# A change to a kernel

A Trainium2 kernel in raw Bass for eight cores. Each change is traced through the code before it is run; then its result is given, and at the end why.

## The kernel

This version passes the check below. Parts that the changes do not touch are left out, as marked.

~~~python
import math
import numpy as np
import ml_dtypes
import concourse.bass as bass
import concourse.mybir as mybir
from concourse.bass_utils import run_bass_kernel_spmd
F32 = mybir.dt.float32
BF16 = mybir.dt.bfloat16
I32 = mybir.dt.int32
AF = mybir.ActivationFunctionType
ALU = mybir.AluOpType
AX = mybir.AxisListType
S = 2048
DM = 2048
H = 16
NOPE = 128
RD = 64
VD = 128
QL = 768
KVL = 512
HID = 5632
NQ = 1024
NT = 16
SCALE = float(1.0 / math.sqrt(192.0))
LN_EPS = 1e-5
RMS_EPS = 1e-6
# ... lines 27 to 40 stand in the diff
C_LO = float(np.float64(2 * np.pi) - np.float64(C_HI) - np.float64(np.float32(C_MID)))
INV2PI = float(1.0 / (2 * np.pi))
LOG1E4_32 = float(np.log(10000.0) / 32.0)
class Count:
# ... lines 45 to 48 left out
    def up(self, *key, by=1):
        self.n += by
        self.table[(self.name,) + key] = self.n
        return self.h, by
    def dma(self, *key):
        return self.up(*key, by=16)
    def also(self, *key):
        self.table[(self.name,) + key] = self.n
    def at(self, *key):
        return self.h, self.table.get((self.name,) + key, 1)
    def now(self):
        return self.h, self.n
class Alloc:
# ... lines 62 to 72 left out
    def sb(self, name, shape, dt, side=None):
        return self.put(name, self.nc.sbuf_tensor("%s__%d" % (name, self.k), shape, dt, side=side))
    def ps(self, name, shape, dt=F32):
        return self.put(name, self.nc.psum_tensor("%s__%d" % (name, self.k), shape, dt))
    def free(self, *names):
        for name in sorted(names, key=lambda n: -self.order[n]):
            self.guards.pop(name).__exit__(None, None, None)
            self.order.pop(name)
class Mem:
    pass
def dram(nc):
    d = Mem()
    def inp(name, shape, dt=F32):
        return nc.dram_tensor(name, shape, dt, kind="ExternalInput").ap()
# ... lines 87 to 98 left out
    d.w_o = inp("w_o", [H * VD, DM])
# ... lines 100 to 104 left out
    d.s_down_b = inp("s_down_b", [128, DM])
    d.y_out = nc.dram_tensor("y", [NQ, DM], F32, kind="ExternalOutput").ap()
    d.x1_scr = nc.dram_tensor("x1_scr", [NQ, DM], F32, kind="Internal").ap()
    return d
def memory(nc):
    al, m = Alloc(nc), Mem()
# ... lines 111 to 118 stand in the diff
    m.epsln = sb("epsln", [128, 1], F32)
    m.epsrms = sb("epsrms", [128, 1], F32)
    m.sgate_c = sb("sgate_c", [128, NH], F32)
    m.sup_c = sb("sup_c", [128, NH], F32)
    m.pos = sb("pos", [128, NT], F32)
    m.second = sb("second", [128, 1], F32)
    m.invf = sb("invf", [128, 32], F32)
    m.invfr = sb("invfr", [128, 32], F32)
    m.st = [sb("st%d" % i, [128, 32], F32) for i in range(3)]
    m.st2 = [sb("st2%d" % i, [128, 32], F32) for i in range(2)]
    m.rs = [sb("rs%d" % i, [128, 8], F32) for i in range(2)]
# ... lines 130 to 145 stand in the diff
    m.cqT = at("cqT", [128, 6, NQ], BF16, 84)
    m.cos = at("cos", [128, NT, 32], F32, 96)
    m.sin = at("sin", [128, NT, 32], F32, 98)
    m.wcq = at("wcq", [128, 16, QL], BF16, 100)
    m.wq = [at("wq%d" % i, [128, 6, 1024], BF16, 100 + 12 * i) for i in range(3)]
    m.wuv = at("wuv", [128, 4, H * VD], BF16, 124)
    m.h = [at("h%d" % i, [128, DM], BF16, 164 + 4 * i) for i in range(2)]
    m.hT = [at("hT%d" % i, [128, 16, 128], BF16, 172 + 4 * i) for i in range(2)]
    m.gkv = at("gkv", [128, KVL], F32, 198)
    m.wkvr = at("wkvr", [128, 16, KVL + RD], BF16, 180)
    m.qa = at("qa", [128, 32, 32], F32, 152)
    m.qb = at("qb", [128, 32, 32], F32, 156)
    m.qr = [at("qr%d" % i, [128, H, 2, 32], BF16, 160 + 2 * i) for i in range(2)]
    m.qrs = [at("qrs%d" % i, [128, H, RD], BF16, 164 + 2 * i) for i in range(2)]
# ... lines 160 to 172 stand in the diff
    m.h2 = [at("h2%d" % i, [128, DM], BF16, (80, 196)[i]) for i in range(2)]
    m.gate = [at("gate%d" % i, [128, NQ], BF16, 80 + 2 * i) for i in range(2)]
    m.h2T = at("h2T", [128, 16, NQ], BF16, 84)
    m.ring = [at("ring%d" % i, [128, 2048], BF16, 116 + 4 * i if i < 5 else 192) for i in range(RING)]
    m.act = [at("act%d" % i, [128, NQ], BF16, 2 * i if i < 32 else 136 + 2 * (i - 32)) for i in range(NH)]
    m.sdbc = at("sdbc", [128, DM], F32, 160)
# ... lines 179 to 181 left out
    m.ps_v = [ps("ps_v%d" % i, [128, 512]) for i in range(2)]
    m.ps_cq = ps("ps_cq", [128, 1024])
    m.ps_t = ps("ps_t", [128, 8, 128], BF16)
    al.free("ps_t", "ps_cq", "ps_v1", "ps_v0", "ps_kv", "ps_h")
    m.ps_nq = ps("ps_nq", [128, 1024])
    m.ps_q = [ps("ps_q%d" % i, [128, 512]) for i in range(2)]
    m.ps_qp = ps("ps_qp", [128, 32, 32])
    m.ps_qt = ps("ps_qt", [64, 16, 128], BF16)
    al.free("ps_qt", "ps_qp")
# ... lines 191 to 201 stand in the diff
    m.ps_gate, m.ps_up = [], []
    for i in range(2):
        m.ps_gate.append(ps("ps_gate%d" % i, [128, 1024]))
        m.ps_up.append(ps("ps_up%d" % i, [128, 1024]))
    al.free("ps_gate0", "ps_gate1", "ps_up0", "ps_up1")
    m.ps_y = [ps("ps_y%d" % i, [128, 512]) for i in range(8)]
# ... lines 208 to 224 left out
        self.wo_in = [c("wo_in%d" % i) for i in range(16)]
# ... lines 226 to 239 left out
def head_of(u):
    return u // UNITS
def slot_of(u):
    return 0 if u % UNITS < 8 else 1
def block_of(u):
    return u % UNITS if u % UNITS < 8 else u % UNITS - 8
def first_of(u):
    return u % UNITS in (0, 8)
def last_of(u):
    return u % UNITS in (7, UNITS - 1)
def pass_of(u):
    return 2 * head_of(u) + slot_of(u)
def is_masked(u):
    return slot_of(u) == 0 or block_of(u) >= 8
# ... lines 254 to 266 stand in the diff
        e.dma_start(out=m.x[x_slot(n)][:, :], in_=src[(n % 8) * 128:(n % 8 + 1) * 128, :]).then_inc(*s.x_in[x_slot(n)].dma(n))
    rows(0)
    e.dma_start(out=m.pos[:, :], in_=d.pos).then_inc(*s.pos_in.dma("positions"))
    rows(1)
    e.dma_start(out=m.gkv[:, :], in_=d.g_kv_b).then_inc(*s.gkv_in.dma("g kv"))
    for n in range(2, NT):
# ... lines 273 to 277 left out
        if n == 5:
            for out_t, in_t in ((m.second[:, :], d.second), (m.gq[:, :], d.g_q_b),
                                (m.sgate_c[:, :], d.s_gate_t), (m.sup_c[:, :], d.s_up_t)):
                e.dma_start(out=out_t, in_=in_t).then_inc(*s.small.dma("constants"))
    for h in range(H):
        e.wait_ge(*s.dve.at("bound", h))
        e.dma_start(out=m.qpe[64:65, h, :], in_=m.bnd[h:h + 1, :]).then_inc(*s.bound_in.dma(h))
    sync_second(e, d, m, s)
def gpsimd_program(e, d, m, s):
# ... lines 287 to 293 left out
    for i in range(4):
        e.dma_start(out=m.wkvr[:, 4 * i:4 * i + 4, :], in_=d.w_kvr[:, 4 * i:4 * i + 4, :]).then_inc(*s.wkvr_in[i].dma("kvr"))
    e.wait_ge(*s.pe.at("kv", 0))
    for i in range(4):
        e.dma_start(out=m.wcq[:, 4 * i:4 * i + 4, :], in_=d.w_cq[:, 4 * i:4 * i + 4, :]).then_inc(*s.wcq_in[i].dma("cq"))
    e.wait_ge(*s.pe.at("kv", 5))
    e.dma_start(out=m.wuv[:, :, :], in_=d.w_uv).then_inc(*s.wuv_in.dma("uv"))
    e.wait_ge(*s.pe.at("projected", NT - 1))
    e.dma_start(out=m.wq[0][:, :, :], in_=d.w_uq_pe).then_inc(*s.wq_in[0].dma("pe"))
# ... lines 303 to 308 stand in the diff
        b = t % 2
        e.wait_ge(*s.dve.at("q products", t))
        if t >= 2:
            e.wait_ge(*s.pe.at("q turned", t - 2))
            e.wait_ge(*s.act.at("q pe squares", t - 2))
        e.tensor_tensor(m.qr[b][:, :, 0, :], qa[:, :, 0, :], qb[:, :, 1, :], ALU.subtract).then_inc(*pool.up("q lower", t))
        e.tensor_tensor(m.qr[b][:, :, 1, :], qa[:, :, 1, :], qb[:, :, 0, :], ALU.add).then_inc(*pool.up("q rotated", t))
# ... lines 316 to 348 stand in the diff
    def turn(n):
        t.wait_ge(*s.act.at("h", n))
        if n == 0:
# ... lines 352 to 355 left out
        for c in range(16):
            i = t.transpose(m.ps_h[:, c, :], m.h[n % 2][:, c * 128:(c + 1) * 128], m.iden[:, :])
            if c in (7, 15):
                i.then_inc(*pe.up("turned", n, c // 8))
# ... lines 360 to 384 left out
    def turn_kv(n):
# ... lines 386 to 389 left out
        elif n:
            t.wait_ge(*s.act.at("kvT", n - 1))
# ... lines 392 to 400 left out
    def values(pair, part):
# ... lines 402 to 404 left out
        kc = 2 * pair + part
        for hg in range(4):
# ... lines 407 to 438 left out
    def rotated_part(n):
        if n:
            t.wait_ge(*s.dve.at("q products", n - 1))
        else:
            t.wait_ge(*s.wq_in[0].at("pe"))
            t.wait_ge(*s.dve.at("cqT", NT - 1))
# ... lines 445 to 449 left out
                             m.wq[0][:, c, half * 512:(half + 1) * 512], start=(c == 0), stop=(c == 5))
        i.then_inc(*pe.up("q pe", n))
    def turn_queries(n):
        t.wait_ge(*s.pool.at("q rotated", n))
        if n:
            t.wait_ge(*s.act.at("q pe", n - 1))
        rows = m.qr[n % 2][:, :, :, :].rearrange("p h two f -> p h (two f)")
        for h in range(H):
            i = t.transpose(m.ps_qt[:, h, :], rows[:, h, :], m.iden[:, :])
        i.then_inc(*pe.up("q turned", n))
    def query_head(h):
        if h % 8 == 0:
            t.wait_ge(*s.wq_in[1 + h // 8].at("no", h // 8))
        for n in range(2):
            j = 2 * h + n
            if h < 8:
                if h:
                    t.wait_ge(*(s.act if n else s.dve).at("q", j - 2))
                elif n:
                    t.wait_ge(*s.dve.at("v", 62))
            elif h < 10:
                if h == 8:
                    t.wait_ge(*(s.act if n else s.dve).at("q", j - 2))
                else:
                    t.wait_ge(*s.dve.at("q products", 7))
            else:
                t.wait_ge(*(s.act if n else s.dve).at("q", j - 4))
            for c in range(6):
                i = t.matmul(m.ps_q[n if h < 8 else j % 4][:, :], m.wq[1 + h // 8][:, c, (h % 8) * 128:(h % 8 + 1) * 128],
                             m.cqT[:, c, n * 512:(n + 1) * 512], start=(c == 0), stop=(c == 5))
            i.then_inc(*pe.up("q", j))
# ... lines 481 to 498 stand in the diff
            t.wait_ge(*s.wuk_in[g % 2].at(g))
        for c in range(4):
            i = t.matmul(out, m.wuk[g % 2][:, c, (h % 4) * 128:(h % 4 + 1) * 128], m.kvT[:, c, n * 512:(n + 1) * 512],
# ... lines 502 to 534 stand in the diff
            if i % UNITS == 0:
# ... lines 536 to 543 stand in the diff
                     m.qpe[:, h, sl * 512 + a0:(sl + 1) * 512], start=False, stop=True).then_inc(*pe.up("scores", i))
# ... lines 545 to 577 stand in the diff
    v.memset(m.kpe[64:65, :], 1.0).then_inc(*dve.up("ones row"))
    after()
    v.memset(m.pick[:, 15:16], 1.0).then_inc(*dve.up("pick"))
    v.wait_ge(*s.pool.at("iota mask"))
    v.tensor_scalar(m.iden[:, :], m.idif[:, :], 0.0, None, ALU.is_equal).then_inc(*dve.up("identity"))
    v.wait_ge(*s.act.at("freq"))
    v.wait_ge(*s.pos_in.at("positions"))
    for n in range(NT):
        v.tensor_scalar(m.ta[:, n, :], m.invf[:, :], m.pos[:, n:n + 1], None, ALU.mult).then_inc(*dve.up("angle"))
    after()
    v.tensor_scalar(m.tk[:, :, :], m.ta[:, :, :], INV2PI, None, ALU.mult).then_inc(*dve.up("turns"))
# ... lines 589 to 592 left out
    for part in (C_HI, C_MID, C_LO):
        after()
        v.tensor_scalar(m.t1[:, :, :], m.tk[:, :, :], part, None, ALU.mult).then_inc(*dve.up("part"))
# ... lines 596 to 599 left out
    def stats(n):
# ... lines 601 to 609 left out
        v.reciprocal(st[:, 27:28], st[:, 26:27]).then_inc(*dve.up("rdev", n))
        after()
        v.tensor_scalar(st[:, 28:29], st[:, 24:25], st[:, 27:28], -1.0, ALU.mult, ALU.mult).then_inc(*dve.up("shift", n))
    def turned_left(n):
        v.wait_ge(*s.pe.at("turned", n, 0))
# ... lines 615 to 617 left out
    def kv_rows(n):
        rs = m.rs[n % 2]
        v.wait_ge(*s.act.at("kv dev", n))
        v.reciprocal(rs[:, 4:5], rs[:, 2:3]).then_inc(*dve.up("kv rdev", n))
        after()
        if n >= 2:
            v.wait_ge(*s.pe.at("kv turned", n - 2))
        v.scalar_tensor_tensor(m.kvn[n % 2][:, 0:KVL], kv_bank(m, n)[:, :], rs[:, 4:5], m.gkv[:, :],
                               ALU.mult, ALU.mult).then_inc(*dve.up("kv", n))
    def rotate_key(n):
        v.wait_ge(*(s.act.at("cq dev", n) if n >= 8 else s.pe.at("projected", n)))
        kr = m.ps_cq[:, QL:QL + RD].rearrange("p (two f) -> p two f", two=2)
        v.tensor_tensor(m.ra[:, 0:2, :], kr, m.cos[:, n, :].unsqueeze(1).to_broadcast([128, 2, 32]), ALU.mult).then_inc(*dve.up("k cos", n))
        v.tensor_tensor(m.ra[:, 2:4, :], kr, m.sin[:, n, :].unsqueeze(1).to_broadcast([128, 2, 32]), ALU.mult).then_inc(*dve.up("k sin", n))
        after()
        v.tensor_sub(m.kvn[n % 2][:, KVL:KVL + 32], m.ra[:, 0, :], m.ra[:, 3, :]).then_inc(*dve.up("k lower", n))
        v.tensor_add(m.kvn[n % 2][:, KVL + 32:KVL + 64], m.ra[:, 1, :], m.ra[:, 2, :]).then_inc(*dve.up("k rotated", n))
    def cq_rows(n):
        rs = m.rs[n % 2]
        v.reciprocal(rs[:, 5:6], rs[:, 3:4]).then_inc(*dve.up("cq rdev", n))
        after()
        if n >= 10:
            v.wait_ge(*s.pe.at("cq turned", n - 2))
        v.scalar_tensor_tensor(m.cqn[n % 2][:, :], m.ps_cq[:, 0:QL], rs[:, 5:6], m.gq[:, :],
                               ALU.mult, ALU.mult).then_inc(*dve.up("cq", n))
    def cq_columns(n):
        v.wait_ge(*s.pe.at("cq turned", n))
        v.tensor_copy(m.cqT[:, :, (n - 8) * 128:(n - 7) * 128], m.ps_t[:, 0:6, :]).then_inc(*dve.up("cqT", n))
# ... lines 646 to 652 stand in the diff
    v.wait_ge(*s.gkv_in.at("g kv"))
    v.wait_ge(*s.act.at("trig"))
    v.tensor_mul(m.tk[:, :, :], m.tk[:, :, :], m.t2[:, :, :]).then_inc(*dve.up("half sine"))
    after()
    v.tensor_scalar(m.tk[:, :, :], m.tk[:, :, :], 2.0, None, ALU.mult).then_inc(*dve.up("sine 2"))
    v.tensor_scalar(m.t2[:, :, :], m.t1[:, :, :], -2.0, 1.0, ALU.mult, ALU.add).then_inc(*dve.up("cosine 2"))
# ... lines 659 to 663 left out
    v.tensor_scalar(m.sin[:, :, :], m.t1[:, :, :], 2.0, None, ALU.mult).then_inc(*dve.up("sin"))
    v.tensor_scalar(m.cos[:, :, :], m.t2[:, :, :], -2.0, 1.0, ALU.mult, ALU.add).then_inc(*dve.up("cos"))
    for n in range(8):
# ... lines 667 to 672 left out
        if n == 7:
            v.wait_ge(*s.small.at("constants"))
            v.tensor_scalar(m.mask[64:128, :], m.mdif[64:128, :], 0.0, m.second[64:128, 0:1], ALU.mult, ALU.add).then_inc(*dve.up("mask"))
# ... lines 676 to 702 left out
    def query_sums(n):
        v.wait_ge(*s.act.at("q pe squares", n))
        v.reduce_sum(m.qsf[:, n % 2, :], m.qrs[n % 2][:, :, :], AX.X).then_inc(*dve.up("q pe sums of", n))
        after()
        v.tensor_copy(m.qs[:, n, :], m.qsf[:, n % 2, :]).then_inc(*dve.up("q pe sums", n))
# ... lines 708 to 713 stand in the diff
            v.wait_ge(*s.pool.at("q rotated", n - 1))
        v.tensor_tensor(m.qa[:, :, :], m.ps_qp[:, :, :], m.cos[:, 8 + n, :].unsqueeze(1).to_broadcast([128, 32, 32]),
                        ALU.mult).then_inc(*dve.up("q cos", n))
        v.tensor_tensor(m.qb[:, :, :], m.ps_qp[:, :, :], m.sin[:, 8 + n, :].unsqueeze(1).to_broadcast([128, 32, 32]),
                        ALU.mult).then_inc(*dve.up("q products", n))
# ... lines 719 to 730 stand in the diff
    def bound(h):
        k2, z, r, w = m.kmx[:, 16:17], m.kmx[:, 17:18], m.kmx[:, 18:19], m.kmx[:, 19:20]
# ... lines 733 to 738 stand in the diff
        after()
        v.scalar_tensor_tensor(w, k2, r, z, ALU.mult, ALU.add).then_inc(*dve.up("root", h))
# ... lines 741 to 776 stand in the diff
    copy(m.kvT[:, :, c0:c0 + 256].rearrange("p c (b k) -> p c b k", b=2)[:, :, :, off:off + 64],
         m.ps_t[:, 0:4, :].rearrange("p c (b k) -> p c b k", b=2)).then_inc(*count.up("kvT rows", n))
    copy(m.kpe[0:64, c0:c0 + 256].rearrange("p (b k) -> p b k", b=2)[:, :, off:off + 64],
         m.ps_t[0:64, 4, :].rearrange("p (b k) -> p b k", b=2)).then_inc(*count.up("kvT", n))
def scalar_program(a, d, m, s):
    act = s.act
    def after():
        a.wait_ge(*act.now())
# ... lines 785 to 788 left out
    def deviation(n):
        st = m.st[n % 3]
        a.wait_ge(*s.dve.at("var", n))
        a.activation(st[:, 26:27], st[:, 25:26], AF.Sqrt, bias=m.epsln[:, 0:1]).then_inc(*act.up("dev", n))
    def normalise(n):
        st = m.st[n % 3]
        a.wait_ge(*s.dve.at("shift", n))
        if n >= 2:
            a.wait_ge(*s.pe.at("turned", n - 2, 1))
        a.activation(m.h[n % 2][:, :], m.x[x_slot(n)][:, :], AF.Identity, bias=st[:, 28:29], scale=st[:, 27:28]).then_inc(*act.up("h", n))
    def turned_right(n):
        a.wait_ge(*s.pe.at("turned", n, 1))
        if n >= 2:
            a.wait_ge(*s.pe.at("projected", n - 2))
        a.activation(m.hT[n % 2][:, 8:16, :], m.ps_h[:, 8:16, :], AF.Copy).then_inc(*act.up("hT", n))
    def copy(out, in_):
        return a.activation(out, in_, AF.Copy)
    def kv_root(n):
        rs = m.rs[n % 2]
        a.wait_ge(*s.pe.at("kv", n))
        if n >= 2:
            a.wait_ge(*s.pe.at("kv turned", n - 2))
        a.activation(m.kvn[n % 2][:, 0:KVL], kv_bank(m, n)[:, :], AF.Square, accum_out=rs[:, 0:1]).then_inc(*act.up("kv squares", n))
        after()
        a.activation(rs[:, 2:3], rs[:, 0:1], AF.Sqrt, scale=1.0 / KVL, bias=m.epsrms[:, 0:1]).then_inc(*act.up("kv dev", n))
    def cq_root(n):
        rs = m.rs[n % 2]
        a.wait_ge(*s.pe.at("projected", n))
        if n >= 10:
            a.wait_ge(*s.pe.at("cq turned", n - 2))
        a.activation(m.cqn[n % 2][:, :], m.ps_cq[:, 0:QL], AF.Square, accum_out=rs[:, 1:2]).then_inc(*act.up("cq squares", n))
        after()
        a.activation(rs[:, 3:4], rs[:, 1:2], AF.Sqrt, scale=1.0 / QL, bias=m.epsrms[:, 0:1]).then_inc(*act.up("cq dev", n))
# ... lines 822 to 828 stand in the diff
    deviation(1)
    normalise(1)
    a.wait_ge(*s.dve.at("sine squared"))
    a.activation(m.t2[:, :, :], m.t1[:, :, :], AF.Sqrt, bias=1.0, scale=-1.0).then_inc(*act.up("trig"))
# ... lines 833 to 840 left out
    for n in range(8, NT):
# ... lines 842 to 851 left out
        if n + 2 < NT:
            normalise(n + 2)
        cq_root(n)
        if n >= 10:
            value_rows(j + 5)
# ... lines 857 to 862 stand in the diff
            a.wait_ge(*s.dve.at("q pe sums", n - 2))
        a.activation(m.qrs[n % 2][:, :, :], m.qr[n % 2][:, :, :, :].rearrange("p h two f -> p h (two f)"),
# ... lines 865 to 870 stand in the diff
        a.activation(m.q[:, h, 512:1024], m.ps_q[1 if h < 8 else (2 * h + 1) % 4][:, :], AF.Copy).then_inc(*act.up("q", 2 * h + 1))
        for n in (1, 0):
            if n:
                after()
            else:
                a.wait_ge(*s.dve.at("q", 2 * h))
            if h:
                a.wait_ge(*s.pe.at("q norms", h - 1, n))
            a.activation(m.qsq[n][:, :], m.q[:, h, n * 512:(n + 1) * 512], AF.Square).then_inc(*act.up("q squares", h, n))
    for n in range(8):
        if n:
            rotated_squares(n - 1)
        query_rows(n)
        if n:
            rotated_columns(n - 1)
# ... lines 886 to 903 stand in the diff
            a.wait_ge(*s.pe.at("scores", i))
            if i >= 4:
# ... lines 906 to 919 stand in the diff
            src = (d.wg if i % 2 == 0 else d.wu)[i // 2, :, :]
        else:
            src = d.wd[(i - 2 * NH) // 11, (i - 2 * NH) % 11, :, :]
        e.dma_start(out=m.stg[i % STG][:, :], in_=src).then_inc(*s.stg_in[i % STG].dma(i))
    for tt in range(8):
# ... lines 925 to 928 left out
        else:
            e.wait_ge(*s.pe.at("k", H - 1, 3))
        e.dma_start(out=m.x1t[b][:, :], in_=d.x_own[tt * 128:(tt + 1) * 128, :]).then_inc(*s.xr_in[b].dma("ln2", tt))
# ... lines 932 to 935 left out
def gpsimd_second(e, d, m, s):
    for tt in range(8):
        e.wait_ge(*s.dve.at("x1", tt, 3))
        e.dma_start(out=d.x1_scr[tt * 128:(tt + 1) * 128, :], in_=m.x1t[tt % 2][:, :]).then_inc(*s.x1_out[tt % 2].dma(tt))
    e.wait_ge(*s.pe.at("o", 7, 3))
    e.dma_start(out=m.sdbc[:, :], in_=d.s_down_b).then_inc(*s.s_down_in.dma("s_down"))
# ... lines 942 to 944 left out
    for ds in range(4):
        for tt in range(8):
            i = ds * 8 + tt
            b = i % 4
            if i >= 4:
                e.wait_ge(*s.dve.at("y", i - 4))
                e.dma_start(out=d.y_out[((i - 4) % 8) * 128:((i - 4) % 8 + 1) * 128, (i - 4) // 8 * 512:((i - 4) // 8 + 1) * 512],
                            in_=m.y1[b][:, :]).then_inc(*s.y_out[b].dma(i - 4))
            e.dma_start(out=m.x1r[b][:, :],
                        in_=d.x1_scr[tt * 128:(tt + 1) * 128, ds * 512:(ds + 1) * 512]).then_inc(*s.x1_in[b].dma(i))
    for i in range(28, 32):
        b = i % 4
        e.wait_ge(*s.dve.at("y", i))
        e.dma_start(out=d.y_out[(i % 8) * 128:(i % 8 + 1) * 128, 1536:2048], in_=m.y1[b][:, :]).then_inc(*s.y_out[b].dma(i))
# ... lines 959 to 965 stand in the diff
        t.wait_ge(*s.act.at("ln2 h", tt))
        if tt:
            t.wait_ge(*s.dve.at("h2T", tt - 1))
            t.wait_ge(*s.act.at("h2T", tt - 1))
        for c in range(16):
# ... lines 971 to 988 stand in the diff
        g = 2 * hc + which
        pp = (m.ps_up if which else m.ps_gate)[hc % 2]
# ... lines 991 to 1014 left out
    for ds in range(4):
# ... lines 1016 to 1025 left out
        for tt in range(8):
            if ds:
                t.wait_ge(*s.dve.at("y", (ds - 1) * 8 + tt))
# ... lines 1029 to 1045 left out
        for tt in range(8):
            part(9, 11, tt).then_inc(*pe.up("y", ds * 8 + tt))
        pe.also("used", g0 + 9)
        pe.also("used", g0 + 10)
def vector_second(v, d, m, s):
# ... lines 1051 to 1056 left out
    for tt in range(8):
        b = tt % 2
        st = m.st2[b]
        for ds in range(4):
            v.wait_ge(*s.pe.at("o", tt, ds))
            if ds == 0:
                v.wait_ge(*s.xr_in[b].at("ln2", tt))
            xp = m.x1t[b][:, ds * 512:(ds + 1) * 512]
# ... lines 1065 to 1070 stand in the diff
            h2t_left(v, m, s, tt - 1)
        if tt < AHEAD:
            cast(tt)
        v.wait_ge(*s.act.at("ln2 dev", tt))
        v.reciprocal(st[:, 27:28], st[:, 26:27]).then_inc(*dve.up("ln2 rdev", tt))
        v.wait_ge(*dve.now())
        v.tensor_scalar(st[:, 28:29], st[:, 24:25], st[:, 27:28], -1.0, ALU.mult, ALU.mult).then_inc(*dve.up("ln2 shift", tt))
    h2t_left(v, m, s, 7)
    for hc in range(NH):
# ... lines 1080 to 1083 left out
        v.scalar_tensor_tensor(m.act[hc][:, :], m.ps_up[hc % 2][:, :], m.sup_c[:, hc:hc + 1], m.gate[hc % 2][:, :],
                               ALU.mult, ALU.mult).then_inc(*dve.up("act", hc))
    v.wait_ge(*s.s_down_in.at("s_down"))
    for ds in range(4):
# ... lines 1088 to 1091 left out
        for tt in range(8):
# ... lines 1093 to 1097 left out
            v.tensor_mul(m.y1[b][:, :], m.ps_y[tt][:, :], m.sdbc[:, ds * 512:(ds + 1) * 512]).then_inc(*dve.up("scaled", i))
# ... lines 1099 to 1101 left out
def h2t_left(v, m, s, tt):
    v.wait_ge(*s.pe.at("h2 turned", tt, 0))
    v.tensor_copy(m.h2T[:, 0:8, tt * 128:(tt + 1) * 128], m.ps_t2[:, 0:8, :]).then_inc(*s.dve.up("h2T", tt))
def scalar_second(a, d, m, s):
    act = s.act
    def h2t_right(tt):
        a.wait_ge(*s.pe.at("h2 turned", tt, 1))
        a.activation(m.h2T[:, 8:16, tt * 128:(tt + 1) * 128], m.ps_t2[:, 8:16, :], AF.Copy).then_inc(*act.up("h2T", tt))
    for tt in range(8):
# ... lines 1111 to 1113 left out
        a.activation(st[:, 26:27], st[:, 25:26], AF.Sqrt, bias=m.epsln[:, 0:1]).then_inc(*act.up("ln2 dev", tt))
# ... lines 1115 to 1150 left out
def kernel(**inputs):
# ... lines 1152 to 1180 left out
    for core in range(8):
# ... lines 1182 to 1192 left out
    for core in range(8):
        b, rows = sels[core]
        y[b][rows] = np.asarray(res.results[core]["y"], dtype=np.float32)
    return y
~~~

## The check

Each version is built for the chip and then run in the instruction-level simulator with its race detector on. The run must end, and the outputs must be finite and agree with the reference within bounds. A version can fail by a data race, a semaphore race, a deadlock, NaN or inf, wrong values, a read of memory that it has not written, or a refusal by the build. The simulator fills memory that was never written with NaN and refuses most reads of bytes that still belong to an earlier tile.

## Change 1, to the kernel above

~~~diff
--- before.py
+++ after.py
@@ -27,14 +27,15 @@
 MAGIC = 8388608.0
 NH = HID // 128
 TOP = 229344
-BASE = TOP - 200 * 1024
+BASE = TOP - 201 * 1024
 STG = 3
 RING = 6
 AHEAD = 4
 UNITS = 24
 NU = H * UNITS
-KRING = 4
-LOOK = 3
+KRING = 3
+LOOK = 2
+VP = VD + 2
 ROOT_BITS = float(0x1FBD1DF5)
 C_HI = 6.28125
 C_MID = float(np.float32(2 * np.pi - C_HI))
@@ -111,8 +112,8 @@
     m.al = al
     sb, ps = al.sb, al.ps
     def at(name, shape, dt, kb):
-        return nc.alloc_sbuf_tensor_at(name, shape, dt, offset=BASE + int(kb * 1024))
-    m.ones_mat = sb("ones_mat", [128, 128], BF16)
+        return nc.alloc_sbuf_tensor_at(name, shape, dt, offset=BASE + int((kb if kb < 64 else kb + 1) * 1024))
+    m.ones_16 = sb("ones_16", [64, 16], BF16)
     m.iden = sb("iden", [128, 128], BF16)
     m.pick = sb("pick", [128, 143], BF16)
     m.mask = sb("mask", [128, 64], BF16)
@@ -130,16 +131,17 @@
     m.qs = sb("qs", [128, 8, 16], BF16)
     m.qsf = sb("qsf", [128, 2, 16], F32)
     m.kmx = sb("kmx", [16, 32], F32)
-    m.ra = sb("ra", [128, 4, 32], F32)
+    m.rec = [sb("rec%d" % i, [128, 2], F32) for i in range(2)]
     m.bnd = sb("bnd", [16, NQ], BF16)
-    m.kvn = [sb("kvn%d" % i, [128, KVL + RD], BF16) for i in range(2)]
+    m.kvn = [sb("kvn0", [128, KVL + RD], BF16), at("kvn1", [128, KVL + RD], BF16, 162.5)]
+    m.ra = at("ra", [128, 4, 32], F32, 162)
     m.x = [at("x%d" % i, [128, DM], F32, 8 * i if i < 4 else 140 + 8 * (i - 4)) for i in range(6)]
     m.ta, m.tk, m.t1, m.t2 = [at("trig%d" % i, [128, NT, 32], F32, 32 + 2 * i) for i in range(4)]
     m.cqn = [at("cqn%d" % i, [128, QL], BF16, 156 + 1.5 * i) for i in range(2)]
     m.gq = at("gq", [128, QL], F32, 159)
     m.idif = at("idif", [128, 128], F32, 46)
     m.mdif = at("mdif", [128, 64], F32, 46.5)
-    m.v = at("v", [128, H, 16, VD], BF16, 0)
+    m.v = at("v", [128, H, 16, VP], BF16, 0)
     m.wo_sb = at("wo_sb", [128, 16, DM], BF16, 0)
     m.kvT = at("kvT", [128, 4, S], BF16, 64)
     m.kpe = at("kpe", [65, S], BF16, 80)
@@ -160,13 +162,14 @@
     m.qsq = [at("qsq%d" % i, [128, 512], BF16, 96 + 2 * i) for i in range(2)]
     m.q = at("q", [128, H, NQ], BF16, 136)
     m.qpe = at("qpe", [65, H, NQ], BF16, 168)
-    m.kno = [at("kno%d" % i, [128, S], BF16, 84 + 4 * i) for i in range(KRING)]
-    m.p = [at("p%d" % i, [128, 512], BF16, 108 + i) for i in range(4)]
-    m.rec = [at("rec%d" % i, [128, 512], F32, 112 + 2 * i) for i in range(2)]
-    m.ksq = at("ksq", [128, S], BF16, 116)
-    m.kpe_sq = at("kpe_sq", [64, S], BF16, 120)
+    m.kno = [at("kno%d" % i, [128, S], BF16, 108 + 4 * i) for i in range(KRING)]
+    m.p = [at("p%d" % i, [128, 512], BF16, 84 + i) for i in range(4)]
+    m.cn = [at("cn%d" % i, [128, 2, 128], BF16, 92 + 0.5 * i) for i in range(2)]
+    m.ksq = at("ksq", [128, S], BF16, 120)
+    m.kpe_sq = at("kpe_sq", [64, S], BF16, 196)
     m.wuk = [at("wuk%d" % i, [128, 4, 512], BF16, 100 + 4 * i) for i in range(2)]
-    m.qn = at("qn", [16, NQ], F32, 132)
+    m.qn = [at("qn%d" % i, [16, NQ], F32, (132, 88)[i]) for i in range(2)]
+    m.wo_last = at("wo_last", [128, DM], BF16, 192)
     m.x1t = [at("x1t%d" % i, [128, DM], F32, 64 + 8 * i) for i in range(2)]
     m.x1r = [at("x1r%d" % i, [128, 512], F32, 64 + 2 * i) for i in range(4)]
     m.y1 = [at("y1%d" % i, [128, 512], F32, 72 + 2 * i) for i in range(4)]
@@ -191,11 +194,11 @@
     m.ps_q += [ps("ps_q%d" % i, [128, 512]) for i in (2, 3)]
     m.ps_k = [ps("ps_k%d" % i, [128, 512]) for i in range(2)]
     al.free("ps_k1", "ps_k0", "ps_q3", "ps_q2", "ps_q1", "ps_q0", "ps_nq")
+    m.ps_x = [None, [ps("ps_x1%d" % i, [128, 512]) for i in range(2)]]
     m.ps_s = [ps("ps_s%d" % i, [128, 512]) for i in range(3)]
-    m.ps_cx = [ps("ps_cx%d" % i, [128, 512]) for i in range(2)]
-    m.ps_sm = [ps("ps_sm%d" % i, [128, 512]) for i in range(2)]
+    m.ps_x[0] = [ps("ps_x0%d" % i, [128, 512]) for i in range(2)]
     m.ps_f = ps("ps_f", [128, 512])
-    al.free("ps_f", "ps_sm1", "ps_sm0", "ps_cx1", "ps_cx0", "ps_s2", "ps_s1", "ps_s0")
+    al.free("ps_f", "ps_x01", "ps_x00", "ps_s2", "ps_s1", "ps_s0", "ps_x11", "ps_x10")
     m.ps_o = [ps("ps_o%d" % i, [128, 512]) for i in range(6)]
     m.ps_t2 = ps("ps_t2", [128, 16, 128], BF16)
     al.free("ps_t2", *["ps_o%d" % i for i in range(6)])
@@ -254,13 +257,24 @@
 def start_of(u):
     return 64 * (block_of(u) % 8) if is_masked(u) else 0
 def key_step(u):
+    h, r = head_of(u), u % UNITS
+    return (h + LOOK, {5: 0, 7: 1, 21: 2, 23: 3}[r]) if h < H - LOOK and r in (5, 7, 21, 23) else None
+def norm_step(u):
+    h, r = head_of(u), u % UNITS
+    if r in (9, 11) and h < H - LOOK:
+        return h + LOOK, (r - 9) // 2
+    return (h - 1 + LOOK, 2 + r // 2) if r in (1, 3) and 1 <= h <= H - LOOK else None
+def ctx_done(u):
     r = u % UNITS
-    return r // 2 if head_of(u) < H - LOOK and r in (1, 3, 5, 7) else None
-def norm_step(u):
-    r = u % UNITS
-    return (r - 10) // 2 if head_of(u) < H - LOOK and r in (10, 12, 14, 16) else None
-def key_count(s, h, n):
-    return s.act if n % 2 or h >= LOOK else s.dve
+    return 4 * head_of(u) + (3, 7, 19, 23).index(r) if r in (3, 7, 19, 23) else None
+def ctx_turn(u):
+    return ctx_done(u - 2) if u >= 2 else None
+def ctx_bank(m, k):
+    return m.ps_x[k // 2 % 2][k % 2]
+def ctx_rows(m, k):
+    return ctx_bank(m, k)[:, 0:2 * (VD + 1)].rearrange("p (c f) -> p c f", c=2)
+def ctx_columns(m, k):
+    return ctx_bank(m, k)[:, 260:388].bitcast(BF16)
 def sync_program(e, d, m, s):
     def rows(n):
         src = d.x_oth if n < 8 else d.x_own
@@ -303,6 +317,7 @@
     e.dma_start(out=m.wq[1][:, :, :], in_=d.w_uq_no[0, :, :, :]).then_inc(*s.wq_in[1].dma("no", 0))
     e.wait_ge(*s.pe.at("v", 63))
     e.dma_start(out=m.wq[2][:, :, :], in_=d.w_uq_no[1, :, :, :]).then_inc(*s.wq_in[2].dma("no", 1))
+    e.memset(m.v[:, :, :, VD:VP], 1.0).then_inc(*pool.up("ones column"))
     qa = m.qa[:, :, :].rearrange("p (h two) f -> p h two f", two=2)
     qb = m.qb[:, :, :].rearrange("p (h two) f -> p h two f", two=2)
     for t in range(8):
@@ -316,33 +331,27 @@
     e.wait_ge(*s.pe.at("q pe", 7))
     for g in range(2):
         e.dma_start(out=m.wuk[g][:, :, :], in_=d.w_uk[g, :, :, :]).then_inc(*s.wuk_in[g].dma(g))
-    def key_squares(h, n):
-        e.wait_ge(*key_count(s, h, n).at("k", h, n))
-        if h:
-            e.wait_ge(*s.pe.at("k norms", h - 1, n))
-        sl = slice(n * 512, (n + 1) * 512)
-        e.tensor_tensor(m.ksq[:, sl], m.kno[h % KRING][:, sl], m.kno[h % KRING][:, sl], ALU.mult).then_inc(*pool.up("k squares", h, n))
-    for h in range(LOOK):
-        for n in range(4):
-            key_squares(h, n)
-    for i in range(NU + 2):
-        if i < NU and is_masked(i):
+    for i in range(NU):
+        if is_masked(i):
             a0 = start_of(i)
+            if a0 % 128:
+                if i >= 4:
+                    e.wait_ge(*s.pe.at("values", i - 4))
+                e.memset(m.p[i % 4][:, a0 - 64:a0], 0.0).then_inc(*pool.up("left of the diagonal", i))
             e.wait_ge(*s.act.at("exp", i))
             e.tensor_tensor(m.p[i % 4][:, a0:a0 + 64], m.p[i % 4][:, a0:a0 + 64], m.mask[:, :], ALU.mult).then_inc(*pool.up("masked", i))
-        if i >= 4 and key_step(i - 4) is not None:
-            key_squares(head_of(i - 4) + LOOK, key_step(i - 4))
-        if i >= 2 and (i - 2) % UNITS == 20:
-            h = head_of(i - 2)
+        h = head_of(i)
+        if i % UNITS == 10:
             if h:
                 e.wait_ge(*s.pe.at("values", h * UNITS - 1))
                 e.dma_start(out=m.wo_sb[:, h - 1, :], in_=d.w_o[(h - 1) * 128:h * 128, :]).then_inc(*s.wo_in[h - 1].dma("o"))
-            if h in (3 - LOOK, 7 - LOOK):
-                g = 2 if h == 3 - LOOK else 3
+            if h == H - 1:
+                e.wait_ge(*s.pe.at("scores", 14 * UNITS - 1))
+                e.dma_start(out=m.wo_last[:, :], in_=d.w_o[h * 128:(h + 1) * 128, :]).then_inc(*s.wo_in[h].dma("o"))
+            if h in (4 - LOOK, 8 - LOOK):
+                g = 2 if h == 4 - LOOK else 3
                 e.wait_ge(*s.pe.at("k", 4 * g - 5, 3))
                 e.dma_start(out=m.wuk[g % 2][:, :, :], in_=d.w_uk[g, :, :, :]).then_inc(*s.wuk_in[g % 2].dma(g))
-    e.wait_ge(*s.pe.at("values", NU - 1))
-    e.dma_start(out=m.wo_sb[:, H - 1, :], in_=d.w_o[(H - 1) * 128:H * 128, :]).then_inc(*s.wo_in[H - 1].dma("o"))
     gpsimd_second(e, d, m, s)
 def tensor_program(t, d, m, s):
     pe = s.pe
@@ -481,18 +490,31 @@
     def query_norms(h):
         for n in range(2):
             t.wait_ge(*s.act.at("q squares", h, n))
+            if h == 0:
+                t.wait_ge(*s.dve.at("k pe max", 0))
+            elif h == 8:
+                t.wait_ge(*s.act.at("q length", 0))
             t.matmul(m.ps_nq[:, n * 512:(n + 1) * 512], m.pick[:, 15 - h:143 - h], m.qsq[n][:, :],
-                     start=(h == 0), stop=(h == H - 1)).then_inc(*pe.up("q norms", h, n))
+                     start=(h % 8 == 0), stop=(h % 8 == 7)).then_inc(*pe.up("q norms", h, n))
+    def rotated_norms():
+        t.wait_ge(*s.dve.at("q pe sums", 7))
+        for n in range(8):
+            t.matmul(m.ps_nq[0:16, n * 128:(n + 1) * 128], m.qs[:, n, :], m.iden[:, :], start=False, stop=False)
+    def rotated_key_norms():
+        t.wait_ge(*s.act.at("k pe squares"))
+        after = m.ps_qt[0:16, :, :].rearrange("p h f -> p (h f)").bitcast(F32)
+        for n in range(4):
+            out = (m.ps_nq[0:16, :] if n < 2 else after)[:, n % 2 * 512:(n % 2 + 1) * 512]
+            t.matmul(out, m.ones_16[:, :], m.kpe_sq[:, n * 512:(n + 1) * 512], start=True, stop=True).then_inc(*pe.up("k pe norms", n))
     for n in range(8):
         rotated_part(n)
+        if n == 0:
+            rotated_key_norms()
         query_head(n)
         if n:
             query_norms(n - 1)
             turn_queries(n - 1)
     turn_queries(7)
-    for h in range(8, H):
-        query_head(h)
-        query_norms(h - 1)
     def project_keys(h, n, out):
         g = h // 4
         if h % 4 == 0 and n == 0:
@@ -502,33 +524,33 @@
                          start=(c == 0), stop=(c == 3))
         i.then_inc(*pe.up("k", h, n))
     def key_norms(h, n, out):
-        t.wait_ge(*s.pool.at("k squares", h, n))
-        t.wait_ge(*s.act.at("k pe squares"))
-        sl = slice(n * 512, (n + 1) * 512)
-        t.matmul(out, m.pick[:, 15 - h:143 - h], m.ksq[:, sl], start=True, stop=False)
-        t.matmul(out, m.pick[0:64, 15 - h:143 - h], m.kpe_sq[:, sl], start=False, stop=True).then_inc(*pe.up("k norms", h, n))
-    def first_keys(h):
-        for n in range(4):
-            j = 4 * h + n
-            if j == 0:
-                t.wait_ge(*s.act.at("q pe", 7))
-            if j >= 2:
-                t.wait_ge(*key_count(s, (j - 2) // 4, j % 2).at("k", (j - 2) // 4, (j - 2) % 4))
-            project_keys(h, n, m.ps_k[j % 2][:, :])
-    def first_norms(h):
-        for n in range(4):
-            if h:
-                t.wait_ge(*s.dve.at("k max", h - 1, n))
-            key_norms(h, n, m.ps_q[n][:, :])
-    first_keys(0)
-    t.wait_ge(*s.dve.at("q pe sums", 7))
-    for n in range(8):
-        t.matmul(m.ps_nq[0:16, n * 128:(n + 1) * 128], m.qs[:, n, :], m.iden[:, :], start=False, stop=False)
+        t.wait_ge(*s.dve.at("k squares", h, n))
+        t.matmul(out, m.pick[:, 15 - h:143 - h], m.ksq[:, n * 512:(n + 1) * 512], start=True, stop=True).then_inc(*pe.up("k norms", h, n))
+    def first_norms(j):
+        if j:
+            t.wait_ge(*s.dve.at("k max", (j - 1) // 4, (j - 1) % 4))
+        key_norms(j // 4, j % 4, m.ps_k[1][:, :])
+    for h in range(8, H):
+        j = h - 8
+        query_head(h)
+        if h == 8:
+            rotated_norms()
+        query_norms(h - 1)
+        if j:
+            t.wait_ge(*s.act.at("k", (j - 1) // 4, (j - 1) % 4))
+        else:
+            t.wait_ge(*s.act.at("q pe", 7))
+        project_keys(j // 4, j % 4, m.ps_k[0][:, :])
+        if j:
+            first_norms(j - 1)
+    rotated_norms()
     query_norms(H - 1)
-    for h in range(1, LOOK):
-        first_keys(h)
-        first_norms(h - 1)
-    first_norms(LOOK - 1)
+    first_norms(7)
+    def turn_context(k):
+        t.wait_ge(*s.dve.at("ctx rows", k))
+        for c in range(2):
+            i = t.transpose(ctx_columns(m, k)[:, c * 128:(c + 1) * 128], m.cn[k % 2][:, c, :], m.iden[:, :])
+        i.then_inc(*pe.up("ctx turned", k))
     for i in range(NU + 2):
         if i < NU:
             h, sl, kc, a0 = head_of(i), slot_of(i), block_of(i), start_of(i)
@@ -536,8 +558,10 @@
                 t.wait_ge(*s.bound_in.at(h))
             if i >= 3:
                 t.wait_ge(*s.act.at("exp", i - 3))
-            elif i == 2:
-                t.wait_ge(*s.dve.at("k max", LOOK - 1, 3))
+            elif i < 2:
+                t.wait_ge(*(s.act if i else s.dve).at("q", 28 + i))
+            else:
+                t.wait_ge(*s.dve.at("q", 30))
             t.matmul(m.ps_s[i % 3][:, a0:512], m.kno[h % KRING][:, kc * 128:(kc + 1) * 128],
                      m.q[:, h, sl * 512 + a0:(sl + 1) * 512], start=True, stop=False)
             t.matmul(m.ps_s[i % 3][:, a0:512], m.kpe[:, kc * 128:(kc + 1) * 128],
@@ -545,33 +569,39 @@
         if i < 2:
             continue
         u = i - 2
-        h, kc, a0, b = head_of(u), block_of(u), start_of(u), pass_of(u) % 2
-        hk, n = h + LOOK, key_step(u)
-        if n is not None:
-            if n:
+        h, kc, p = head_of(u), block_of(u), pass_of(u)
+        if key_step(u) is not None:
+            hk, n = key_step(u)
+            if n % 2:
                 t.wait_ge(*s.act.at("k", hk, n - 1))
-            elif h:
+            elif n:
+                t.wait_ge(*s.dve.at("k max", hk, 1))
+            else:
                 t.wait_ge(*s.dve.at("k max", hk - 1, 3))
             project_keys(hk, n, m.ps_f[:, :])
-        n = norm_step(u)
-        if n is not None:
-            if n:
-                t.wait_ge(*s.dve.at("k max", hk, n - 1))
-            else:
-                t.wait_ge(*s.act.at("k", hk, 3))
+        if norm_step(u) is not None:
+            hk, n = norm_step(u)
+            t.wait_ge(*(s.dve.at("k max", hk, n - 1) if n % 2 else s.act.at("k", hk, n + 1)))
             key_norms(hk, n, m.ps_f[:, :])
-        t.wait_ge(*(s.pool.at("masked", u) if is_masked(u) else s.act.at("exp", u)))
-        if first_of(u) and pass_of(u) >= 2:
-            t.wait_ge(*s.dve.at("ctx", pass_of(u) - 2))
-        t.matmul(m.ps_cx[b][:, a0:512], m.v[:, h, kc, :], m.p[u % 4][:, a0:512], start=first_of(u), stop=last_of(u))
-        t.matmul(m.ps_sm[b][:, a0:512], m.ones_mat[:, :], m.p[u % 4][:, a0:512], start=first_of(u),
-                 stop=last_of(u)).then_inc(*pe.up("values", u))
+        if ctx_turn(u) is not None:
+            turn_context(ctx_turn(u))
+        first = start_of(u) // 128
+        for c in range(3, first - 1, -1):
+            if c == 3:
+                t.wait_ge(*s.act.at("exp", u))
+            if c == first and is_masked(u):
+                t.wait_ge(*s.pool.at("masked", u))
+            if kc == 0 and c % 2 and p >= 2:
+                t.wait_ge(*s.dve.at("ctx", 2 * (p - 2) + c // 2))
+            i2 = t.matmul(ctx_rows(m, 2 * p + c // 2)[:, c % 2, :], m.p[u % 4][:, c * 128:(c + 1) * 128], m.v[:, h, kc, 0:VD + 1],
+                          start=(kc == 0 and c % 2 == 1), stop=(kc == 8 * slot_of(u) + 2 * c + 1))
+        i2.then_inc(*pe.up("values", u))
     tensor_second(t, d, m, s)
 def vector_program(v, d, m, s):
     dve = s.dve
     def after():
         v.wait_ge(*dve.now())
-    v.memset(m.ones_mat[:, :], 1.0).then_inc(*dve.up("ones"))
+    v.memset(m.ones_16[:, :], 1.0).then_inc(*dve.up("ones"))
     v.memset(m.pick[:, :], 0.0).then_inc(*dve.up("zeros"))
     v.memset(m.epsln[:, :], LN_EPS).then_inc(*dve.up("eps"))
     v.memset(m.epsrms[:, :], RMS_EPS).then_inc(*dve.up("eps"))
@@ -646,7 +676,7 @@
     def value_rows(n):
         kc, hg = n // 4, n % 4
         v.wait_ge(*s.pe.at("v", n))
-        v.tensor_copy(m.v[:, hg * 4:(hg + 1) * 4, kc, :], m.ps_v[0][:, :].rearrange("p (h f) -> p h f", h=4)).then_inc(*dve.up("v", n))
+        v.tensor_copy(m.v[:, hg * 4:(hg + 1) * 4, kc, 0:VD], m.ps_v[0][:, :].rearrange("p (h f) -> p h f", h=4)).then_inc(*dve.up("v", n))
     stats(0)
     turned_left(0)
     stats(1)
@@ -708,6 +738,13 @@
     def query_rows(h):
         v.wait_ge(*s.pe.at("q", 2 * h))
         v.tensor_copy(m.q[:, h, 0:512], m.ps_q[0 if h < 8 else (2 * h) % 4][:, :]).then_inc(*dve.up("q", 2 * h))
+    def rotated_key_max():
+        for i in range(2):
+            ps = m.ps_qt[0:16, :, :].rearrange("p h f -> p (h f)").bitcast(F32) if i else m.ps_nq[0:16, :]
+            v.wait_ge(*s.pe.at("k pe norms", 2 * i + 1))
+            v.reduce_max(m.kmx[:, 20 + i:21 + i], ps, AX.X).then_inc(*dve.up("k pe max", i))
+        after()
+        v.reduce_max(m.kmx[:, 22:23], m.kmx[:, 20:22], AX.X).then_inc(*dve.up("k pe max of all"))
     for n in range(8):
         v.wait_ge(*s.pe.at("q pe", n))
         if n:
@@ -719,12 +756,15 @@
         query_rows(n)
         if n:
             query_sums(n - 1)
+        else:
+            rotated_key_max()
     query_sums(7)
-    for h in range(8, H):
-        query_rows(h)
-    def key_rows(h, n, ps):
-        v.wait_ge(*s.pe.at("k", h, n))
-        v.tensor_copy(m.kno[h % KRING][:, n * 512:(n + 1) * 512], ps).then_inc(*dve.up("k", h, n))
+    def key_squares(h, n):
+        sl = slice(n * 512, (n + 1) * 512)
+        v.wait_ge(*s.act.at("k", h, n))
+        if h:
+            v.wait_ge(*s.pe.at("k norms", h - 1, n))
+        v.tensor_tensor(m.ksq[:, sl], m.kno[h % KRING][:, sl], m.kno[h % KRING][:, sl], ALU.mult).then_inc(*dve.up("k squares", h, n))
     def key_max(h, n, ps):
         v.wait_ge(*s.pe.at("k norms", h, n))
         v.reduce_max(m.kmx[:, n:n + 1], ps, AX.X).then_inc(*dve.up("k max", h, n))
@@ -733,6 +773,8 @@
         after()
         v.reduce_max(k2, m.kmx[:, 0:4], AX.X).then_inc(*dve.up("k max of", h))
         after()
+        v.tensor_add(k2, k2, m.kmx[:, 22:23]).then_inc(*dve.up("k max of both", h))
+        after()
         v.tensor_scalar(z.bitcast(I32), k2.bitcast(I32), 0.5, ROOT_BITS, ALU.mult, ALU.add).then_inc(*dve.up("root guess", h))
         after()
         v.reciprocal(r, z).then_inc(*dve.up("over guess", h))
@@ -741,36 +783,44 @@
         after()
         if h:
             v.wait_ge(*s.bound_in.at(h - 1))
-        else:
-            v.wait_ge(*s.act.at("q length"))
-        v.tensor_scalar(m.bnd[:, :], m.qn[:, :], w, -0.51, ALU.mult, ALU.mult).then_inc(*dve.up("bound", h))
-    def first_bound(h):
-        for n in range(4):
-            key_max(h, n, m.ps_q[n][0:16, :])
-        bound(h)
-    for h in range(LOOK):
-        for n in (0, 2):
-            key_rows(h, n, m.ps_k[0][:, :])
-        if h:
-            first_bound(h - 1)
-    first_bound(LOOK - 1)
-    def normalise(p):
-        h, sl, b = p // 2, p % 2, p % 2
-        v.wait_ge(*s.pe.at("values", h * UNITS + (UNITS - 1 if sl else 7)))
-        v.reciprocal(m.rec[b][:, :], m.ps_sm[b][:, :]).then_inc(*dve.up("one over sum", p))
-        after()
-        v.scalar_tensor_tensor(m.q[:, h, sl * 512:(sl + 1) * 512], m.ps_cx[b][:, :], 1.0, m.rec[b][:, :],
-                               ALU.mult, ALU.mult).then_inc(*dve.up("ctx", p))
+        if h in (0, 8):
+            v.wait_ge(*s.act.at("q length", h // 8))
+        v.tensor_scalar(m.bnd[:, :], m.qn[h // 8][:, :], w, -0.51, ALU.mult, ALU.mult).then_inc(*dve.up("bound", h))
+    for h in range(8, H):
+        j = h - 8
+        query_rows(h)
+        if j:
+            key_max((j - 1) // 4, (j - 1) % 4, m.ps_k[1][0:16, :])
+        if j == 4:
+            bound(0)
+        key_squares(j // 4, j % 4)
+    key_max(1, 3, m.ps_k[1][0:16, :])
+    bound(1)
+    def normalise(k):
+        v.reciprocal(m.rec[k % 2][:, :], ctx_rows(m, k)[:, :, VD]).then_inc(*dve.up("one over sum", k))
+        after()
+        if k >= 2:
+            v.wait_ge(*s.pe.at("ctx turned", k - 2))
+        v.tensor_tensor(m.cn[k % 2][:, :, :], ctx_rows(m, k)[:, :, 0:VD],
+                        m.rec[k % 2][:, :].unsqueeze(2).to_broadcast([128, 2, VD]), ALU.mult).then_inc(*dve.up("ctx rows", k))
     for u in range(NU):
-        h = head_of(u)
-        if last_of(u):
-            normalise(pass_of(u))
-        n = norm_step(u)
-        if n is not None:
-            key_max(h + LOOK, n, m.ps_f[0:16, :])
+        if u and key_step(u - 1) is not None:
+            key_squares(*key_step(u - 1))
+        if ctx_turn(u) is not None:
+            context_columns(v, m, s, ctx_turn(u))
+        if ctx_done(u) is not None:
+            v.wait_ge(*s.pe.at("values", u))
+            normalise(ctx_done(u))
+        if norm_step(u) is not None:
+            h, n = norm_step(u)
+            key_max(h, n, m.ps_f[0:16, :])
             if n == 3:
-                bound(h + LOOK)
+                bound(h)
     vector_second(v, d, m, s)
+def context_columns(v, m, s, k):
+    v.wait_ge(*s.pe.at("ctx turned", k))
+    q0 = k % 4 * 256
+    v.tensor_copy(m.q[:, k // 4, q0:q0 + 256], ctx_columns(m, k)).then_inc(*s.dve.up("ctx", k))
 def kv_columns(copy, e, m, s, count, n):
     off, c0 = (64, n * 256) if n < 8 else (0, (n - 8) * 256)
     e.wait_ge(*s.pe.at("kv turned", n))
@@ -822,7 +872,7 @@
     def value_rows(n):
         kc, hg = n // 4, n % 4
         a.wait_ge(*s.pe.at("v", n))
-        a.activation(m.v[:, hg * 4:(hg + 1) * 4, kc, :], m.ps_v[1][:, :].rearrange("p (h f) -> p h f", h=4), AF.Copy).then_inc(*act.up("v", n))
+        a.activation(m.v[:, hg * 4:(hg + 1) * 4, kc, 0:VD], m.ps_v[1][:, :].rearrange("p (h f) -> p h f", h=4), AF.Copy).then_inc(*act.up("v", n))
     deviation(0)
     normalise(0)
     turned_right(0)
@@ -857,6 +907,8 @@
             value_rows(j + 7)
     for j in range(49, 64, 2):
         value_rows(j)
+    a.wait_ge(*s.dve.at("kvT", NT - 1))
+    a.activation(m.kpe_sq[:, :], m.kpe[0:64, :], AF.Square).then_inc(*act.up("k pe squares"))
     def rotated_squares(n):
         a.wait_ge(*s.pool.at("q rotated", n))
         if n >= 2:
@@ -865,6 +917,8 @@
                      AF.Square).then_inc(*act.up("q pe squares", n))
     def rotated_columns(n):
         a.wait_ge(*s.pe.at("q turned", n))
+        if n == 0:
+            a.wait_ge(*s.pe.at("k pe norms", 3))
         a.activation(m.qpe[0:64, :, n * 128:(n + 1) * 128], m.ps_qt[:, :, :], AF.Copy).then_inc(*act.up("q pe", n))
     def query_rows(h):
         a.wait_ge(*s.pe.at("q", 2 * h + 1))
@@ -886,18 +940,18 @@
     rotated_squares(7)
     rotated_columns(7)
     a.wait_ge(*s.dve.at("q pe sums", 7))
-    for h in range(8, H):
-        query_rows(h)
+    def query_lengths(g):
+        a.wait_ge(*s.pe.at("q norms", 8 * g + 7, 1))
+        a.activation(m.qn[g][:, :], m.ps_nq[0:16, :], AF.Sqrt).then_inc(*act.up("q length", g))
     def key_rows(h, n, ps):
         a.wait_ge(*s.pe.at("k", h, n))
         a.activation(m.kno[h % KRING][:, n * 512:(n + 1) * 512], ps, AF.Copy).then_inc(*act.up("k", h, n))
-    for h in range(LOOK):
-        for n in (1, 3):
-            key_rows(h, n, m.ps_k[1][:, :])
-        if h == 0:
-            a.activation(m.kpe_sq[:, :], m.kpe[0:64, :], AF.Square).then_inc(*act.up("k pe squares"))
-            a.wait_ge(*s.pe.at("q norms", H - 1, 1))
-            a.activation(m.qn[:, :], m.ps_nq[0:16, :], AF.Sqrt).then_inc(*act.up("q length"))
+    for h in range(8, H):
+        query_rows(h)
+        if h == 8:
+            query_lengths(0)
+        key_rows((h - 8) // 4, (h - 8) % 4, m.ps_k[0][:, :])
+    query_lengths(1)
     for i in range(NU + 2):
         if i < NU:
             a0 = start_of(i)
@@ -906,14 +960,14 @@
                 a.wait_ge(*s.pe.at("values", i - 4))
             a.activation(m.p[i % 4][:, a0:512], m.ps_s[i % 3][:, a0:512], AF.Exp, scale=SCALE).then_inc(*act.up("exp", i))
         if i >= 2 and key_step(i - 2) is not None:
-            key_rows(head_of(i - 2) + LOOK, key_step(i - 2), m.ps_f[:, :])
+            key_rows(*key_step(i - 2), m.ps_f[:, :])
     scalar_second(a, d, m, s)
 def ring_free(s, i):
     return s.pe.at("used", i - RING)
 def sync_second(e, d, m, s):
     def weights(i):
         if i == 0:
-            e.wait_ge(*s.pe.at("values", NU - 1))
+            e.wait_ge(*s.pe.at("scores", 12 * UNITS - 1))
         if i >= STG:
             e.wait_ge(*s.dve.at("cast", i - STG))
         if i < 2 * NH:
@@ -959,7 +1013,7 @@
     for i in range(28, 32):
         e.wait_ge(*s.y_out[i % 4].at(i))
 def o_bank(tt, ds):
-    return (tt * 4 + ds + 4) % 6
+    return (tt * 4 + ds + 2) % 6
 def tensor_second(t, d, m, s):
     pe = s.pe
     def turn(tt):
@@ -971,18 +1025,28 @@
             i = t.transpose(m.ps_t2[:, c, :], m.h2[tt % 2][:, c * 128:(c + 1) * 128], m.iden[:, :])
             if c in (7, 15):
                 i.then_inc(*pe.up("h2 turned", tt, c // 8))
-    t.wait_ge(*s.dve.at("ctx", 2 * H - 1))
+    def turn_context(k):
+        t.wait_ge(*s.dve.at("ctx rows", k))
+        for c in range(2):
+            i = t.transpose(ctx_columns(m, k)[:, c * 128:(c + 1) * 128], m.cn[k % 2][:, c, :], m.iden[:, :])
+        i.then_inc(*pe.up("ctx turned", k))
+    t.wait_ge(*s.dve.at("ctx", 4 * H - 3))
     for tt in range(8):
         for ds in range(4):
             n = tt * 4 + ds
             if n >= 6:
                 t.wait_ge(*s.dve.at("x1", (n - 6) // 4, (n - 6) % 4))
+            elif n >= 4:
+                t.wait_ge(*s.dve.at("ctx", 4 * H - 6 + n))
             for c in range(16):
                 if n == 0:
                     t.wait_ge(*s.wo_in[c].at("o"))
                 i = t.matmul(m.ps_o[o_bank(tt, ds)][:, :], m.q[:, c:c + 1, tt * 128:(tt + 1) * 128],
-                             m.wo_sb[:, c:c + 1, ds * 512:(ds + 1) * 512], start=(c == 0), stop=(c == 15))
+                             m.wo_sb[:, c:c + 1, ds * 512:(ds + 1) * 512] if c < H - 1 else m.wo_last[:, ds * 512:(ds + 1) * 512],
+                             start=(c == 0), stop=(c == 15))
             i.then_inc(*pe.up("o", tt, ds))
+            if n == 0:
+                turn_context(4 * H - 1)
         if tt:
             turn(tt - 1)
     def gate_up(hc, which, nt):
@@ -1065,6 +1129,8 @@
             v.tensor_add(xp, m.ps_o[o_bank(tt, ds)][:, :], xp).then_inc(*dve.up("x1", tt, ds))
             v.wait_ge(*dve.now())
             v.bn_stats(st[:, ds * 6:(ds + 1) * 6], xp).then_inc(*dve.up("x1 stats", tt, ds))
+            if tt == 0 and ds == 0:
+                context_columns(v, m, s, 4 * H - 1)
         v.wait_ge(*dve.now())
         v.bn_aggr(st[:, 24:26], st[:, 0:24]).then_inc(*dve.up("ln2 var", tt))
         if tt:
~~~

### Trace

1. Hunks in order.
- Constants: BASE one KiB lower, KRING 3, LOOK 2, VP 130. `at` adds 1 KiB from kb 64 up; `ones_mat` becomes `ones_16`.
- SBUF map: `kvn1` and `ra` leave `sb`; `v` gets 130 columns. `kno`, `p`, `cn`, `ksq`, `kpe_sq`, two `qn` and `wo_last` are placed.
- PSUM: `ps_x` replaces `ps_cx` and `ps_sm`.
- Schedule helpers: `key_step`, `norm_step`, `ctx_*`.
- Pool: ones column, left-of-diagonal memset, weight DMAs at r = 10; squares removed.
- PE: query norms in two groups of 8 heads, rotated key norms, first keys interleaved with heads 8 to 15, contexts as query rows, context transposes.
- DVE: key squares, `rotated_key_max`, new bound, new normalise, `context_columns`.
- ACT: early `kpe_sq`, `query_lengths(g)`, key rows all on ACT.
- Second half: earlier stage loads, `o_bank` + 2, `wo_last`, last context turn.

2. Does the small pool still fit? BASE falls 1024 B. The pool loses 1152 (`kvn1`) + 512 (`ra`) + about 224 (`ones_mat`) and gains two 8-byte `rec`, so the need falls by more than the limit. At the top, 200 + 1 KiB above TOP − 201 KiB ends at TOP. `v` takes 16·16·130·2 = 66560 B = 65 KiB, and `kvT` starts at 64 + 1. No space fault.

3. Do `wo_sb` slots hit live `v`? Slot h−1 ends at 4096h; `v` of head h starts at 4160h, higher. `e.wait_ge(*s.pe.at("values", h * UNITS - 1))` frees heads up to h−1. The last slot is moved to `wo_last` at 192, which is `qpe` heads 12 and 13 (168 + 2·12); it waits for scores 14·24−1, the last of head 13. Ordered.

4. `kpe_sq` at 196..200 lies over `qpe` heads 14 and 15 and the old `gkv`. ACT writes it after dve "kvT" 15. `rotated_columns(0)` waits pe "k pe norms" 3 before the first `qpe` write. Closed by that wait. `kvn1` (162.5..163.625) and `ra` lie over `qr[1]`; the pool's first write there follows "q products", which follows the PE's q pe matmuls and so all kv turns.

5. Accumulation bits. A bank holds two groups of 129 columns. At kc = 0 the order is c = 3 (start), 2, 1 (start), 0. The Trainium skill's PSUM page says a start clears the whole bank's bits and that a later group in disjoint columns then overwrites. c = 2 and c = 0 therefore overwrite. A bf16 transpose also clears the bank's bits, so could it hit an open group? Bank k = 4h gets its last matmul at r = 3 and is turned at r = 5; k = 4h+1 at 7 and 9; 4h+2 at 19 and 21; 4h+3 at 23 and 1 of the next head. The next odd pass begins at r = 8. None is open.

6. `p` left half. At i = 1, a0 = 64, columns 0..64 are memset and 64..512 come from exp. The PE waits "masked" at c == first, and the memset precedes that on the pool's counter. Blocks c > first read neither pool range. For i < 4 the pool has already waited exp 0, after scores 0, so the `cqT` bytes (84..96) are dead. Good.

7. `ps_f` order for head 2: projections at u = 5, 7, norms at 9, 11, projections at 21, 23, norms at 25, 27. Each waits for the reader of the previous one: "k max" 1,3; "k" 2,0; "k" 2,1; "k max" 2,0; "k max" 2,1; "k" 2,2; "k" 2,3; "k max" 2,2. DVE issues the squares one unit after the projection, before the max that needs them. Bound 2 comes at u = 27, and scores of head 2 start at 48. No cycle.

8. Query norms in two groups. Group 0: `query_norms(0)` starts, `rotated_norms()` after head 8, `query_norms(7)` stops. ACT at h = 8 runs `query_lengths(0)` after pe "q norms" 7,1. `query_norms(8)` waits "q length" 0 before restarting `ps_nq`. The PSUM side is ordered. The new part is the time at which `qn[0]` is written: formerly after the norms of head 15, now during head 8. What lies under it?

9. `m.qn = [at("qn%d" % i, [16, NQ], F32, (132, 88)[i]) ...]`: `qn[0]` is 4096 B per partition, 132..136, partitions 0..15. `m.wq = [at("wq%d" % i, [128, 6, 1024], BF16, 100 + 12 * i) ...]`: `wq[2]` is 12288 B, 124..136. Both get the same +1 KiB. So `qn[0]` covers the last 4096 B of `wq[2]`, which are c = 4 and c = 5 (2048 B each), on 16 partitions.

10. Who still reads `wq[2]`? `query_head(h)` takes `m.wq[1 + h // 8]` for c in 0..5, so heads 8 to 15 all read it. PE order is: head 8, rotated norms, norms 7, k 0,0, head 9, then `query_norms(8)` with its "q length" 0 wait. Head 9 waits only dve "q products" 7, plus in front of it act "q pe" 7 for the key projection. Neither follows or precedes "q length" 0. On ACT, `a.wait_ge(*s.pe.at("q norms", 8 * g + 7, 1))` covers PE work up to norms 7, not head 9. The write of `qn[0]` and the head 9 reads of `wq[2]` are unordered and overlap in bytes. Heads 10 to 15 follow the "q length" 0 wait, so they read fp32 lengths as bf16 weights on every schedule.

11. Could something reload or relocate `wq[2]`? The pool's only load is at `v` 63, "no" 1, before the query loop, and no printed line moves it. The other half, `qn[1]` at 88..92, lies in `cqT`, but is written after pe "q norms" 15,1, past head 15. That one is sound; the two offsets are in effect swapped in risk.

12. Remaining places. First keys: `kno0` 108..112 lies on `wq[0]`, `kno1`, `kno[2]` and `ksq` on `wq[1]`, all dead by head 8. `sync_second` now waits scores 12·24−1; the placement of `stg` is left out, though 168..192 would fit heads 0 to 11. `wo_last` shares 192 with `ring5`; the printed casts before the o phase ends are tt < 4, and the later ones are left out.

13. Weighing: the certain fault is `qn[0]` over the live `wq[2]`. It is met first as an unordered ACT write against PE reads by head 9. The wrong queries for heads 10 to 15 would follow, as a stale-tile read or wrong values. The forecast is that the race detector reports the pair.

Verdict before the run: it fails with a data race (chance of passing: 4 in 100).

### Result

The version failed with a data race.

~~~text
PsumBankConflict: PSUM bank conflict (core 0): PE WRITE(ps_qt__36) and the earlier DVE READ(ps_qt__36) both use PSUM bank 6, partitions 0-31, and nothing orders them: the earlier instruction is DVE instruction #343 and engine PE is only synchronized with DVE instructions through #342.
Prior Instruction I-12286 : DVE TensorReduce out=[dt.float32@kmx__21_set+21:[[32, 16], [1, 1]]] in=[dt.float32@ps_qt__36_set:[[1024, 16], [1, 1024]]] op=AluOpType.max axis=AxisListType.X  update:S[dve_done]++1
Current Instruction I-2268 :  PE Matmult out=[dt.bfloat16@ps_qt__36_set:[[2048, 64], [1, 128]]] in=[dt.bfloat16@iden__1_set:[[128, 128], [1, 128]], dt.bfloat16@qr0_80_set:[[1024, 128], [1, 64]]] start_tensor_calc=True stop_tensor_calc=True is_transpose=True tile_size=(128, 64) tile_position=(0, 0) 
~~~

## Why change 1 failed

Another version passed the same check. Against the failing version (the hunks that bear on the fault; one other is left out):

~~~diff
--- before.py
+++ after.py
@@ -162,13 +162,13 @@
     m.qsq = [at("qsq%d" % i, [128, 512], BF16, 96 + 2 * i) for i in range(2)]
     m.q = at("q", [128, H, NQ], BF16, 136)
     m.qpe = at("qpe", [65, H, NQ], BF16, 168)
-    m.kno = [at("kno%d" % i, [128, S], BF16, 108 + 4 * i) for i in range(KRING)]
+    m.kno = [at("kno%d" % i, [128, S], BF16, (108, 112, 132)[i]) for i in range(KRING)]
     m.p = [at("p%d" % i, [128, 512], BF16, 84 + i) for i in range(4)]
     m.cn = [at("cn%d" % i, [128, 2, 128], BF16, 92 + 0.5 * i) for i in range(2)]
     m.ksq = at("ksq", [128, S], BF16, 120)
     m.kpe_sq = at("kpe_sq", [64, S], BF16, 196)
     m.wuk = [at("wuk%d" % i, [128, 4, 512], BF16, 100 + 4 * i) for i in range(2)]
-    m.qn = [at("qn%d" % i, [16, NQ], F32, (132, 88)[i]) for i in range(2)]
+    m.qn = [at("qn%d" % i, [16, NQ], F32, (116, 88)[i]) for i in range(2)]
     m.wo_last = at("wo_last", [128, DM], BF16, 192)
     m.x1t = [at("x1t%d" % i, [128, DM], F32, 64 + 8 * i) for i in range(2)]
     m.x1r = [at("x1r%d" % i, [128, 512], F32, 64 + 2 * i) for i in range(4)]
@@ -462,6 +462,8 @@
         t.wait_ge(*s.pool.at("q rotated", n))
         if n:
             t.wait_ge(*s.act.at("q pe", n - 1))
+        else:
+            t.wait_ge(*s.dve.at("k pe max", 1))
         rows = m.qr[n % 2][:, :, :, :].rearrange("p h two f -> p h (two f)")
         for h in range(H):
             i = t.transpose(m.ps_qt[:, h, :], rows[:, h, :], m.iden[:, :])
~~~

The Trainium skill's PSUM page says a PE write and a DVE read must be ordered per bank and quadrant. The message applies this to bank 6, partitions 0-31.

`rotated_key_norms` puts its last two results into `ps_qt`. In `rotated_key_max`, DVE reads `ps_nq` as "k pe max" 0, then `ps_qt` as "k pe max" 1. Both follow "q products" 0 and "q" 0 on DVE.

The only DVE wait in PE's `query_norms(0)` is `s.dve.at("k pe max", 0)`; its other wait is ACT's "q squares". `turn_queries(0)` then waits `s.pool.at("q rotated", n)`, which rests on "q products" 0, and its "q pe" wait is skipped at n = 0. PE is therefore known to be past #342, and the read of `ps_qt` is #343. The transposes (I-2268) write the bank with that read unordered.

The added `else: t.wait_ge(*s.dve.at("k pe max", 1))` supplies the missing order. It is a cure, since the transposes can no longer start before the maximum is taken.

A chip can be harmed. By the skill page, overlap raises `PSUM_COLLISION` and colliding reads return wrong data. A transpose that lands earlier also overwrites the norms, giving a wrong bound. Whether the timing overlaps was not run.

The trace in hindsight. The outcome was reached by a wrong cause. Steps 9 and 10 decided it, with `qn[0]` over `wq[2]`. Recounted, 132..136 does cover c = 4 and 5 of 124..136, and heads 10 to 15 read after "q length" 0. That is a second, real fault, which this message does not show. The passing version lacks it: `qn[0]` moves to 116, in `wq[1]`, dead after head 7, and `kno[2]` moves to 132.

Step 13 is false: "met first as an unordered ACT write against PE reads by head 9". The first conflict is PE against DVE on `ps_qt`, before head 8. Step 10 also says of "q products" 7 and "q pe" 7 that "Neither follows or precedes" "q length" 0. That is false of both: ACT waits the pool's "q rotated" 7, which follows "q products" 7, and issues "q pe" 7, before `query_lengths(0)`; the write and the head 9 reads are unordered all the same. Step 4 used the ACT wait on "k pe norms" 3 only for `kpe_sq` and never looked at `ps_qt`, and step 8 ordered only `ps_nq`. Step 12 rested partly on left-out lines for `stg`.

To carry over. When a change borrows a PSUM tensor for a second purpose, pair its last new reader with the next writer's waits at the first trip, where an `if n` guard may skip one. A wait for the read of one borrowed tensor does not cover a later read of another.
